# A change to a kernel

A Trainium2 kernel in raw Bass for eight cores. Each change is traced through the code before it is run; then its result is given, and at the end why.

## The inputs

The reference program's inputs, by name, type and shape, before any split over the cores:

~~~text
L0_attn_x: float32 [32, 512, 256]
L0_attn_ln_w: float32 [256]
L0_attn_ln_b: float32 [256]
L0_attn_w_xproj: float32 [256, 192]
L0_attn_w_dt: float32 [64, 256]
L0_attn_b_dt: float32 [256]
L0_attn_A_log: float32 [256, 64]
L0_attn_Dp: float32 [256]
L0_attn_w_out: float32 [256, 256]
L0_ffn_Win: float32 [256, 64]
L0_ffn_bin_: float32 [64]
L0_ffn_W1: float32 [64, 16]
L0_ffn_b1: float32 [64, 16]
L0_ffn_W2: float32 [64, 16]
L0_ffn_b2: float32 [64]
L0_ffn_Wout: float32 [64, 256]
L0_ffn_bout: float32 [256]
~~~

## The kernel

This version passes the check below. Parts that the changes do not touch are left out, as marked.

~~~python
import concourse.bass as bass
from concourse import mybir
from contextlib import ExitStack
F32 = mybir.dt.float32
BF16 = mybir.dt.bfloat16
ALU = mybir.AluOpType
ACT = mybir.ActivationFunctionType
AX = mybir.AxisListType
class Signal:
    def __init__(self, handle, per_tile, tiles):
        self.handle, self.per_tile, self.tiles = handle, per_tile, tiles
class Step:
    setup = None
    def __init__(self, r):
        self.r = r
    def of(self, signal, tile, count=None):
        per = signal.per_tile
        value = min(per * (self.r + tile) + (per if count is None else count), per * signal.tiles)
        return (signal.handle, value) if value > 0 else (self.setup.handle, 1)
def build(nc, x, per_row, x_proj, dt_proj, out_proj, bout, out, NS, M, INNER):
    TOKENS, D = x.shape
    P = 128
    H2 = D // P
    RANK = dt_proj.shape[0] - 1
    SEQ = 512
    TILES = TOKENS // P
    TC = 64
    CHUNKS = TOKENS // TC
    SEQ_TILES = SEQ // P
    G = 4
    QD = P // G
    QT = TC // G
    PARTS = 3 * H2
    TERMS = 3 * PARTS
    W = TC + 1
    UNITS = 8
    UC = P // UNITS
    NK = INNER // 2
    EPS = 1e-5
    WEIGHT_LOADS = 4
    LEAD, LAG = 3, 2
    RING = 5
    C_RING = 4
    STATS_X, NORM_X, TURN_LN, SCALE_X = 0, 3, 6, 6
    PROJECT_DT_B, PROJECT_C, SUM_DT, TAKE_T = 12, 14, 15, 15
    EXP_T, SUM_U, LN_U, RECIP_U, TURN_DX_FIRST, TURN_DX = 0, 1, 2, 3, 4, 9
    FIRST_INPUTS = (3, 3, 4, 5, 7, 9, 11, 12)
    Y_TURN, PLACE_C = 2, 3
    MIX, ADD_X = (14, 15), 14
    LAST_Y_PARTS, LAST_Y_SUM = 2, (8, 11)
    LAST_Y, LAST_MIX, LAST_TILE = 4, 6, {7: (0, 1), 8: (2, 3), 10: (4, 5)}
    NORM_X1, TURN_X1, COPY_X1, SUM_S, HIDDEN = 0, 3, 3, 4, (4, 5, 6, 7)
    SUM_G, BIAS_G, SUM_F, ADD_X1 = (8, 9), 9, 10, 10
    assert H2 * NS == P and H2 * M == P and UC * TC == 1024
    ctx = ExitStack()
    with ctx:
        def sb(name, shape, dt=F32):
            return ctx.enter_context(nc.sbuf_tensor(name, shape, dt))
        def sig(name, per_tile=1):
            return Signal(ctx.enter_context(nc.semaphore(name)), per_tile, TILES)
        delta_dram = nc.dram_tensor("delta_parts", (TILES, PARTS, P * P), BF16, kind="Internal").ap()
        dx_dram = nc.dram_tensor("dx_parts", (TILES, PARTS, P * P), BF16, kind="Internal").ap()
        b_dram = nc.dram_tensor("b_parts", (TILES, PARTS, P * P), BF16, kind="Internal").ap()
        a_dram = nc.dram_tensor("a_parts", (1, PARTS, P * P), BF16, kind="Internal").ap()
        state = sb("state", [P, 2, P, W])
        decay = sb("decay", [P, 4, UC, W])
        a_rows = sb("a_rows", [P, QD, P], BF16)
        b_rows = sb("b_rows", [P, 2, QT, P], BF16)
        delta_rows = sb("delta_rows", [P, 2, G, QD // 2, TC], BF16)
        dx_rows = sb("dx_rows", [P, 2, G, QT, P], BF16)
        c_cols = sb("c_cols", [P, 2, TC, 32])
        x_in = sb("x_in", [P, D])
        x_ln = sb("x_ln", [P, D])
        x_hat = sb("x_hat", [P, D])
        xn_t = sb("xn_t", [P, 2, H2, P])
        xd_t = sb("xd_t", [P, RING, H2, P])
        sp_t = sb("sp_t", [P, H2, P])
        sp_ln = sb("sp_ln", [P, H2, P])
        sp_e = sb("sp_e", [P, H2, P])
        sp_u = sb("sp_u", [P, H2, P])
        sp_c = sb("sp_c", [P, H2, P])
        sp_r = sb("sp_r", [P, H2, P])
        delta_parts = sb("delta_parts_sb", [P, 3, H2, P], BF16)
        dx_parts = sb("dx_parts_sb", [P, H2, 3, P], BF16)
        b_parts = sb("b_parts_sb", [P, 3, H2, P], BF16)
        c_t = sb("c_t", [P, C_RING, P])
        dtr_t = sb("dtr_t", [RANK + 1, P])
        y_tok = sb("y_tok", [P, P])
        z_t = sb("z_t", [P, H2, P])
        x_res = sb("x_res", [P, D])
        x1 = sb("x1", [P, D])
        x1_ln = sb("x1_ln", [P, D])
        x1_t = sb("x1_t", [P, H2, P])
        hidden = sb("hidden", [P, NK, P])
        g_t = sb("g_t", [P, P])
        y_out = sb("y_out", [P, D])
        stats = sb("stats", [P, 3, 6])
        moments = sb("moments", [P, 3, 2])
        rstd = sb("rstd", [P, 3, 2])
        x_rec = sb("x_rec", [P, 1])
        wdt_sb = sb("wdt_sb", [RANK + 1, D])
        bout_sb = sb("bout_sb", [1, D])
        ones_row = sb("ones_row", [1, P])
        ident = sb("ident", [P, P])
        minus_ident = sb("minus_ident", [P, P], BF16)
        w2_diag = sb("w2_diag", [P, NK, M])
        g_bias = sb("g_bias", [P, 1])
        hidden_bias = sb("hidden_bias", [P, NK])
        def parts_of(packed, shapes):
            views, at = [], 0
            for a, b in shapes:
                views.append(packed[:, at:at + a * b].rearrange("p (a b) -> p a b", a=a))
                at += a * b
            assert at == packed.shape[1]
            return views
# ... lines 116 to 121 left out
        wout_sb, win_sb, fout_sb = parts_of(out_proj_sb, ((H2, D), (H2, P), (1, D)))
        minus_half = sb("minus_half", [P, 2])
        def ps(name, shape):
            return ctx.enter_context(nc.psum_tensor(name, shape, F32))
        exponent_ps = ps("exponent_ps", [P, 1024])
        input_ps = ps("input_ps", [P, 1024])
        y_ps = ps("y_ps", [P, 512])
        tr_ps = ps("tr_ps", [P, 512])
        proj_ps = ps("proj_ps", [P, 512])
        post_ps = ps("post_ps", [P, 512])
        (per_row_loaded, weights_loaded, ident_zeroed, ident_made, rows_zeroed, a_rows_zeroed, c_zeroed,
         setup_dve, setup_act, setup_done, a_split, a_written, a_loaded, ffn_setup, ffn_biased, diag_made,
         ffn_ready) = (
            sig(name, 0) for name in (
                "per_row_loaded", "weights_loaded", "ident_zeroed", "ident_made", "rows_zeroed", "a_rows_zeroed",
                "c_zeroed", "setup_dve", "setup_act", "setup_done", "a_split", "a_written", "a_loaded", "ffn_setup",
                "ffn_biased", "diag_made", "ffn_ready"))
        exponent_filled = sig("exponent_filled", 16)
        decay_made = sig("decay_made", 16)
        input_filled = sig("input_filled", 16)
        input_placed = sig("input_placed", 16)
        scanned = sig("scanned", 16)
        carried = sig("carried", 4)
        c_placed = sig("c_placed", 4)
        y_summed = sig("y_summed", 2)
        y_copied = sig("y_copied", 2)
        y_turned = sig("y_turned", 2)
        z_made = sig("z_made", 2)
        b_written = sig("b_written", 64)
        delta_written = sig("delta_written", 32)
# ... lines 152 to 159 left out
        xn_made = sig("xn_made", 4)
# ... lines 161 to 176 left out
        mixed = sig("mixed")
# ... lines 178 to 189 left out
        def is_tile(j):
            return 0 <= j < TILES
        def is_chunk(c):
            return 0 <= c < CHUNKS
        def slot_before(st, k, s):
            if s > 0:
                return st, k, s - 1
            return (st, 0, UNITS - 1) if k else (Step(st.r - 1), 1, UNITS - 1)
        def first_chunk(st, k):
            return 2 * st.r + k + 1 == 0
        def first_input_ps(s):
            return exponent_ps if s % 2 == 0 else input_ps
        def last_chunk(st, k):
            return 2 * st.r + k == CHUNKS - 1
        def exponent_of(st, k, s):
            return input_ps if last_chunk(st, k) and s % 2 else exponent_ps
        def first_units(st, slot):
            return [u for u in range(UNITS) if st.r == -1 and FIRST_INPUTS[u] == slot]
        def y_slot(st, k, after):
            return UNITS * k + after if st.r < TILES or k == 0 else LAST_Y + after // 2
        def mix_slot(st, h):
            return MIX[h] if st.r < TILES else LAST_MIX
        def add_x_slot(st):
            return ADD_X if st.r < TILES else LAST_MIX
        def post_of(st, tile):
            return post_ps if st.r + tile < TILES - 1 else input_ps[:, 512:]
        def x1_of(st, tile):
            return x1 if st.r + tile < TILES - 1 else x_in
        def run_finish(finish, st, slot):
            if st.r > TILES and slot in sum(LAST_TILE.values(), ()):
                return
            finish(st, slot)
            for s in LAST_TILE.get(slot, ()) if st.r == TILES else ():
                finish(Step(TILES + 1), s)
        def run_steps(step):
            for i in range(-LEAD, TILES + LAG):
                step(Step(i))
        def every_part_thrice(dram):
            return dram.unsqueeze(1).broadcast_to([PARTS, 3, dram.shape[1]])
        def all_parts_thrice(dram):
            return dram.unsqueeze(0).broadcast_to([3, PARTS, dram.shape[1]])
        def token_group(dram, g):
            return dram[:, g * 2 * QT * P:(g + 1) * 2 * QT * P].rearrange("r (q c) -> q r c", c=P)
        OLD = LEAD - 1
        def softplus_rest_of_u(eng, st):
            eng.wait_ge(*st.of(u_made, OLD))
            eng.scalar_tensor_tensor(sp_c[:, :, :], sp_u[:, :, :], 1.0, sp_e[:, :, :], ALU.subtract, ALU.subtract)\
               .then_inc(softplus_steps.handle, 1)
# ... lines 238 to 248 left out
        def split(eng, st, rest, parts, signal):
            eng.tensor_copy(parts[0], rest).then_inc(signal.handle, 1)
            eng.wait_ge(*st.of(signal, OLD, 1))
            eng.tensor_tensor(rest, rest, parts[0], ALU.subtract).then_inc(signal.handle, 1)
            eng.wait_ge(*st.of(signal, OLD, 2))
            eng.tensor_copy(parts[1], rest).then_inc(signal.handle, 1)
            eng.wait_ge(*st.of(signal, OLD, 3))
            eng.tensor_tensor(parts[2], rest, parts[1], ALU.subtract).then_inc(signal.handle, 1)
        def split_delta(eng, st):
            eng.wait_ge(*st.of(softplus_steps, OLD))
            eng.wait_ge(*st.of(delta_written, OLD - 1))
            split(eng, st, sp_t[:, :, :], [delta_parts[:, a, :, :] for a in range(3)], delta_split)
        def dx_slot(st):
            return TURN_DX_FIRST if st.r + OLD == 0 else TURN_DX
        def dx_in_psum(h=None):
            if h is None:
                return proj_ps[:, 0:D].rearrange("p (h g q) -> p h q g", h=H2, g=G)
            return proj_ps[:, h * P:(h + 1) * P]
        def b_in_psum():
            return proj_ps[:, P:P + NS]
# ... lines 269 to 271 left out
        def _(sp):
            sp.dma_start(x_in[:, :], x[0:P, :]).then_inc(x_loaded.handle, 16)
            sp.dma_start(per_row_sb[:, :], per_row).then_inc(per_row_loaded.handle, 16)
            loads = [sp.dma_start(dst, src).then_inc(weights_loaded.handle, 16) for dst, src in (
                (x_proj_sb[:, :], x_proj), (wdt_sb[:, :], dt_proj), (out_proj_sb[:, :], out_proj),
                (bout_sb[:, :], bout))]
# ... lines 278 to 289 left out
            def load_delta(st, k, half):
                if not is_chunk(2 * st.r + k):
                    return
                sp.wait_ge(*st.of(exponent_filled, 0, 8 * (k - 1) + 4 * (half + 1)))
                for g in range(G):
                    lo = k * P * TC + (g * QD + half * (QD // 2)) * TC
                    sp.dma_start(delta_rows[32 * g:32 * g + TERMS, half, g, :, :].rearrange("p q t -> p (q t)"),
                                 every_part_thrice(delta_dram[st.r, :, lo:lo + QD // 2 * TC])
                                 ).then_inc(delta_loaded[half].handle, 16)
# ... lines 299 to 318 left out
            def write_b(st):
                sp.wait_ge(*st.of(b_split, 2))
                for g in range(G):
                    sp.dma_start(token_group(b_dram[st.r + 2], g),
                                 b_parts[g:P:G, :, :, :].rearrange("p a h c -> p (a h) c")
                                 ).then_inc(b_written.handle, 16)
            def write_delta(st):
                sp.wait_ge(*st.of(delta_split, 2))
                for k in range(2):
                    sp.dma_start(
                        delta_dram[st.r + 2, :, k * P * TC:(k + 1) * P * TC].rearrange("r (p t) -> p r t", t=TC),
                        delta_parts[:, :, :, k * TC:(k + 1) * TC].rearrange("p a h t -> p (a h) t")
                    ).then_inc(delta_written.handle, 16)
            def write_dx(st):
                sp.wait_ge(*st.of(dx_split, 2))
                for g in range(G):
                    sp.dma_start(token_group(dx_dram[st.r + 2], g),
                                 dx_parts[g:P:G, :, :, :].rearrange("p h a c -> p (h a) c")
                                 ).then_inc(dx_written.handle, 16)
            def load_x(tile):
                sp.dma_start(x_in[:, :], x[tile * P:(tile + 1) * P, :]).then_inc(x_loaded.handle, 16)
            def step(st):
                r = st.r
                first = r == -1
                load_delta(st, 1, 0)
                if first:
                    sp.wait_ge(rows_zeroed.handle, 1)
                else:
                    load_b(st, 0)
                load_dx(st, 0)
                if first:
                    sp.wait_ge(*st.of(delta_written, 1))
                    for half in range(2):
                        load_delta(Step(0), 0, half)
                load_delta(st, 1, 1)
                if is_tile(r + LEAD + 1):
                    sp.wait_ge(*st.of(normed, LEAD, 1))
                    load_x(r + LEAD + 1)
                if r == -LEAD:
                    load_a()
                    write_b(Step(-2))
                if is_tile(r - 1):
                    sp.wait_ge(*st.of(x1_steps, -2, 1))
                    sp.dma_start(x_res[:, :], x[(r - 1) * P:r * P, :]).then_inc(res_loaded.handle, 16)
                load_b(st, 1)
                load_dx(st, 1)
                if is_tile(r - 2):
                    sp.wait_ge(*st.of(out_made, -2))
                    sp.dma_start(out[(r - 2) * P:(r - 1) * P, :], y_out[:, :]).then_inc(out_stored.handle, 16)
                if not first:
                    sp.wait_ge(*st.of(delta_written, 1))
                    load_delta(Step(r + 1), 0, 0)
                if r == -2:
                    load_b(Step(-1), 0)
                    write_dx(st)
                    write_delta(st)
                elif is_tile(r + 2):
                    write_dx(st)
                    write_delta(st)
                if r > -LEAD and is_tile(r + LEAD):
                    write_b(Step(r + 1))
                if not first:
                    load_delta(Step(r + 1), 0, 1)
            run_steps(step)
# ... lines 383 to 385 left out
        def _(pe):
            mm = pe.matmul
            pe.wait_ge(setup_done.handle, 1)
            pe.wait_ge(weights_loaded.handle, 16 * WEIGHT_LOADS)
            def exponent(st, k, s):
                pe.wait_ge(*st.of(decay_made, 0, 8 * k + s - (1 if last_chunk(st, k) and s > 0 else 0)))
                if last_chunk(st, k) and s == 1:
                    pe.wait_ge(*st.of(input_placed, 0))
                if st.r == 0 and k == 0 and s == 0:
                    pe.wait_ge(*st.of(input_placed, 0, 8))
                if s % 4 == 0:
                    pe.wait_ge(*st.of(delta_loaded[s // 4], 0, 64 * (k + 1)))
                for q in range(4 * s, 4 * s + 4):
                    last = mm(exponent_of(st, k, s)[:, (q % 4) * G * TC:(q % 4 + 1) * G * TC], a_rows[:, q, :],
                              delta_rows[:, s // 4, :, q % (QD // 2), :], start=True, stop=True)
                last.then_inc(exponent_filled.handle, 1)
            def scan_input(st, k, s):
                kn = (k + 1) % 2
                filled = first_input_ps(s) if first_chunk(st, k) else input_ps
                pe.wait_ge(*st.of(input_placed, 0, 8 * (k + 1) + s - (1 if first_chunk(st, k) else 0)))
                if s == 0:
                    pe.wait_ge(*st.of(rows_loaded[kn], k))
                for n in range(2):
                    q = 2 * s + n
                    last = mm(filled[:, n * 512:(n + 1) * 512], b_rows[:, kn, q, :],
                              dx_rows[:, kn, :, q, :], start=True, stop=True)
                last.then_inc(input_filled.handle, 1)
            def last_y_sum(st, part):
                units, channels = UNITS // LAST_Y_PARTS, P // LAST_Y_PARTS
                ch = slice(part * channels, (part + 1) * channels)
                pe.wait_ge(*st.of(c_placed, 0))
                pe.wait_ge(*st.of(decay_made, 0))
                pe.wait_ge(*st.of(scanned, 0, UNITS + (part + 1) * units))
                for q in range(QT):
                    for g in range(G):
                        t = QT * g + q
                        last = mm(input_ps[32 * g:32 * g + 32, ch], c_cols[:, 1, t, :], state[:, 1, ch, 1 + G * q + g],
                                  start=(q == 0), stop=(q == QT - 1))
                if part == LAST_Y_PARTS - 1:
                    last.then_inc(y_summed.handle, 1)
            def turn_y(st, k):
                pe.wait_ge(*st.of(y_copied, 0, k - 1))
                if k == 0:
                    pe.wait_ge(*st.of(t_taken, LEAD - 1))
                else:
                    pe.wait_ge(*st.of(xn_made, LEAD))
                pe.transpose(tr_ps[:, 0:P], y_tok[:, :], ident[:, :]).then_inc(y_turned.handle, 1)
            def y_sum(st, k, s):
                kp = (k + 1) % 2
                if s == 0:
                    pe.wait_ge(*st.of(c_placed, 0, 2 * k))
                    pe.wait_ge(*st.of(y_copied, 0, k - 1))
                    pe.wait_ge(*st.of(scanned, 0, 8 * k))
                for n in range(2):
                    for g in range(G):
                        t = QT * g + 2 * s + n
                        last = mm(y_ps[32 * g:32 * g + 32, 0:P], c_cols[:, kp, t, :], state[:, kp, :, 1 + G * (2 * s + n) + g],
                                  start=(s == 0 and n == 0), stop=(s == UNITS - 1 and n == 1))
                if s == UNITS - 1:
                    last.then_inc(y_summed.handle, 1)
            def step(st):
                r = st.r
                if r == 0:
                    pe.wait_ge(a_loaded.handle, 16 * G)
                if r == LAG:
                    pe.wait_ge(ffn_ready.handle, 1)
                for k in range(2):
                    for s in range(UNITS):
                        if is_chunk(2 * r + k):
                            exponent(st, k, s)
                        before, kb, sb = slot_before(st, k, s)
                        if is_chunk(2 * before.r + kb - 1) and before.r < TILES:
                            y_sum(before, kb, sb)
                        for part in range(LAST_Y_PARTS):
                            if UNITS * (2 * r + k) + s == LAST_Y_SUM[part] + UNITS * (CHUNKS - 1):
                                last_y_sum(Step(TILES - 1), part)
                        if is_chunk(2 * before.r + kb + 1) and not first_chunk(before, kb):
                            scan_input(before, kb, sb)
                        for c in range(2):
                            if UNITS * k + s == y_slot(st, c, Y_TURN) and is_chunk(2 * r + c - 2):
                                turn_y(st, c)
                        for unit in first_units(st, UNITS * k + s):
                            scan_input(st, 1, unit)
                        prepare(st, UNITS * k + s)
                        run_finish(finish, st, UNITS * k + s)
            def prepare(st, slot):
                r = st.r
                if slot == TURN_LN and is_tile(r + LEAD):
                    pe.wait_ge(*st.of(normed, LEAD))
                    pe.wait_ge(*st.of(z_made, 0, -1))
                    pe.wait_ge(*st.of(t_taken, LEAD - 1))
                    for h in range(H2):
                        pe.transpose(tr_ps[:, h * P:(h + 1) * P], x_ln[:, h * P:(h + 1) * P], ident[:, :])
                    for h in range(H2):
                        last = pe.transpose(tr_ps[:, (2 + h) * P:(3 + h) * P], x_hat[:, h * P:(h + 1) * P],
                                            ident[:, :])
                    last.then_inc(x_turned.handle, 1)
                if slot == PROJECT_DT_B and is_tile(r + LEAD):
                    pe.wait_ge(*st.of(xn_made, LEAD))
                    pe.wait_ge(*st.of(dx_split, LEAD - 1))
                    for h in range(H2):
                        last = mm(proj_ps[0:RANK, 0:P], wx_sb[:, h, 0:RANK], xn_t[:, (r + LEAD) % 2, h, :],
                                  start=(h == 0), stop=(h == H2 - 1))
                    for h in range(H2):
                        last = mm(proj_ps[:, P:P + NS], xn_t[:, (r + LEAD) % 2, h, :], wx_sb[:, h, RANK:RANK + NS],
                                  start=(h == 0), stop=(h == H2 - 1))
                    last.then_inc(projected.handle, 1)
                for a in range(2):
                    if slot == PROJECT_DT_B + 1 + a and is_tile(r + LEAD):
                        pe.wait_ge(*st.of(b_split, LEAD, a + 1))
                        mm(b_in_psum(), minus_ident[:, :], b_parts[:, a, 0, 0:NS], start=False, stop=True,
                           skip_group_check=True)\
                            .then_inc(b_rest.handle, 1)
                if slot == PROJECT_C and is_tile(r + LEAD):
                    for h in range(H2):
                        last = mm(proj_ps[:, 2 * P:3 * P], wc_sb[:, h, :], xn_t[:, (r + LEAD) % 2, h, :],
                                  start=(h == 0), stop=(h == H2 - 1))
                    last.then_inc(projected.handle, 1)
                if slot == SUM_DT and is_tile(r + LEAD):
                    pe.wait_ge(*st.of(proj_copied, LEAD, 1))
                    pe.wait_ge(*st.of(z_made, 0, 0))
                    for h in range(H2):
                        last = mm(tr_ps[:, h * P:(h + 1) * P], wdt_sb[:, h * P:(h + 1) * P], dtr_t[:, :],
                                  start=True, stop=True)
                    last.then_inc(dt_summed.handle, 1)
                for a in range(2):
                    if is_tile(r + OLD) and slot == dx_slot(st) + 1 + a:
                        pe.wait_ge(*st.of(dx_split, OLD, a + 1))
                        for h in range(H2):
                            last = mm(dx_in_psum(h), minus_ident[:, :],
                                      dx_parts[:, h, a, :].rearrange("p (q g) -> p g q", g=G), start=False,
                                      stop=True, skip_group_check=True)
                        last.then_inc(dx_rest.handle, 1)
                if is_tile(r + OLD) and slot == dx_slot(st):
                    pe.wait_ge(*st.of(softplus_steps, LEAD - 1))
                    pe.wait_ge(*st.of(proj_copied, LEAD - 1))
                    for h in range(H2):
                        last = mm(dx_in_psum(h), sp_e[:, h, :], ident[:, :], start=(h == 0), stop=True, is_transpose=True,
                                  skip_group_check=True)
                    last.then_inc(dx_turned.handle, 1)
            def finish(st, slot):
                r = st.r
                for h in range(H2):
                    if slot == mix_slot(st, h) and is_tile(r - 1):
                        pe.wait_ge(*st.of(z_made, -1))
                        if r < TILES:
                            pe.wait_ge(*st.of(out_made, -2))
# ... lines 533 to 551 left out
                if slot in SUM_G:
# ... lines 553 to 555 left out
                    for n in range(at, at + part):
                        half = n % 2
                        last = mm(post[half * M:(half + 1) * M, 2 * P:3 * P], w2_diag[:, n, :], hidden[:, n, :],
                                  start=(n < 2), stop=(n >= NK - 2))
                    if slot == SUM_G[-1]:
                        last.then_inc(g_summed.handle, 1)
                if slot == SUM_F:
                    pe.wait_ge(*st.of(g_made, -2))
                    mm(post[:, 0:D], g_t[:, :], fout_sb[:, 0, :], start=True, stop=False)
                    mm(post[:, 0:D], ones_row[:, :], bout_sb[:, :], start=False, stop=True)\
                        .then_inc(f_summed.handle, 1)
            run_steps(step)
        @block.scalar
        def _(act):
# ... lines 570 to 573 left out
            def place_input(st, k, s, filled):
                act.wait_ge(*st.of(input_filled, 0, 8 * (k + 1) + s + 1))
                if s == UNITS - 1:
                    act.wait_ge(*st.of(carried, 0, 2 * k + 2))
                act.activation(state[:, (k + 1) % 2, :, 1 + 2 * G * s:1 + 2 * G * (s + 1)],
                               filled[:, :].rearrange("p (t d) -> p d t", t=2 * G),
                               ACT.Copy).then_inc(input_placed.handle, 1)
            def step(st):
                r = st.r
                for k in range(2):
                    for s in range(UNITS):
                        if is_chunk(2 * r + k):
                            act.wait_ge(*st.of(exponent_filled, 0, 8 * k + s + 1))
                            act.wait_ge(*st.of(scanned, 0, 8 * k + s + 1 - 4))
                            act.activation(decay[:, s % 4, :, 1:W],
                                           exponent_of(st, k, s)[:, :].rearrange("p (d t) -> p d t", t=TC),
                                           ACT.Exp).then_inc(decay_made.handle, 1)
                        before, kb, sb = slot_before(st, k, s)
                        if is_chunk(2 * before.r + kb + 1) and not first_chunk(before, kb):
                            place_input(before, kb, sb, input_ps)
                        slot = UNITS * k + s
                        for unit in first_units(st, slot):
                            place_input(st, 1, unit, first_input_ps(unit))
                        if slot == TAKE_T and is_tile(r + LEAD):
                            act.wait_ge(*st.of(dt_summed, LEAD))
                            act.wait_ge(*st.of(delta_split, LEAD - 1))
                            for to, f in ((sp_ln, ACT.Abs), (sp_t, ACT.Relu)):
                                act.activation(to[:, :, :], tr_ps[:, 0:D].rearrange("p (h t) -> p h t", h=H2), f)\
                                   .then_inc(t_taken.handle, 1)
                        if slot == EXP_T and is_tile(r + LEAD - 1):
                            act.wait_ge(*st.of(t_taken, LEAD - 1))
                            act.wait_ge(*st.of(dx_turned, LEAD - 2))
                            act.activation(sp_e[:, :, :], sp_ln[:, :, :], ACT.Exp, scale=-1.0)\
                               .then_inc(e_made.handle, 1)
                        if slot == SUM_U and is_tile(r + LEAD - 1):
                            act.wait_ge(*st.of(e_made, LEAD - 1))
                            act.activation(sp_u[:, :, :], sp_e[:, :, :], ACT.Identity, bias=1.0).then_inc(u_made.handle, 1)
                        if slot == LN_U and is_tile(r + LEAD - 1):
                            act.wait_ge(*st.of(u_made, LEAD - 1))
                            act.activation(sp_ln[:, :, :], sp_u[:, :, :], ACT.Ln).then_inc(ln_made.handle, 1)
                        if slot == RECIP_U and is_tile(r + LEAD - 1):
                            act.wait_ge(*st.of(ln_made, LEAD - 1))
                            act.activation(sp_r[:, :, :], sp_ln[:, :, :], ACT.Exp, scale=-1.0)\
                               .then_inc(r_made.handle, 1)
                        split_parts(st, slot)
                        run_finish(feed_forward, st, slot)
            def split_parts(st, slot):
                for a in range(3):
                    if is_tile(st.r + OLD) and slot == dx_slot(st) + a:
                        if a == 0:
                            act.wait_ge(*st.of(dx_turned, OLD))
                            act.wait_ge(*st.of(dx_written, OLD - 1))
                        else:
                            act.wait_ge(*st.of(dx_rest, OLD, a))
                        act.activation(dx_parts[:, :, a, :].rearrange("p h (q g) -> p h q g", g=G), dx_in_psum(),
                                       ACT.Copy).then_inc(dx_split.handle, 1)
                    if is_tile(st.r + LEAD) and slot == PROJECT_DT_B + a:
                        if a == 0:
                            act.wait_ge(*st.of(projected, LEAD, 1))
                            act.activation(dtr_t[0:RANK, :], proj_ps[0:RANK, 0:P], ACT.Copy)\
                               .then_inc(proj_copied.handle, 1)
                            act.wait_ge(*st.of(b_written, LEAD - 1))
                            act.wait_ge(a_written.handle, 16 * H2)
                        else:
                            act.wait_ge(*st.of(b_rest, LEAD, a))
                        if a == 2:
                            act.wait_ge(*st.of(projected, LEAD))
                        blocks = b_parts[:, a, :, :].rearrange("p h (b c) -> p (h b) c", c=NS)
                        act.activation(blocks[:, 0:2 * H2:3, :], b_in_psum().unsqueeze(1).broadcast_to([P, H2, NS]),
                                       ACT.Copy).then_inc(b_split.handle, 1)
                if is_tile(st.r + LEAD) and slot == PROJECT_C:
                    act.wait_ge(*st.of(c_placed, LEAD - C_RING))
                    act.activation(c_t[:, (st.r + LEAD) % C_RING, :], proj_ps[:, 2 * P:3 * P], ACT.Copy)\
                       .then_inc(proj_copied.handle, 1)
            def feed_forward(st, slot):
# ... lines 649 to 651 left out
                if slot == COPY_X1:
                    act.wait_ge(*st.of(x1_turned, -2))
                    act.activation(x1_t[:, :, :], post[:, 0:D].rearrange("p (h t) -> p h t", h=H2), ACT.Copy)\
                       .then_inc(x1_copied.handle, 1)
                if slot == BIAS_G:
# ... lines 657 to 662 left out
                at = HIDDEN.index(slot) * part
                act.wait_ge(ffn_biased.handle, 1)
                act.wait_ge(*st.of(s_summed, -2))
                act.wait_ge(*st.of(g_summed, -3))
# ... lines 667 to 671 left out
        def _(dve):
            def made(signal):
                count = [0]
                def then(op):
                    count[0] += 1
                    op.then_inc(signal.handle, 1)
                    dve.wait_ge(signal.handle, count[0])
                return then
# ... lines 680 to 687 left out
            dve.wait_ge(ident_made.handle, 1)
            dve.tensor_scalar(minus_ident[:, :], ident[:, :], -1.0, None, ALU.mult).then_inc(setup_done.handle, 1)
            def split_a():
                dve.wait_ge(setup_act.handle, 1)
# ... lines 692 to 698 left out
                            then(dve.tensor_tensor(sp_e[:, h, 0:NS], sp_e[:, h, 0:NS], part, ALU.subtract))
                dve.engine_nop().then_inc(a_split.handle, 1)
            def ffn_constants():
                then = made(ffn_setup)
                then(dve.tensor_scalar(hidden_bias[:, :], by_pair[:, 0, :], b2_bin[:, 0, 1:2], None, ALU.mult))
                then(dve.tensor_tensor(hidden_bias[:, :], hidden_bias[:, :], by_pair[:, 1, :], ALU.add))
                then(dve.tensor_copy(g_bias[0:M, :], b2_bin[0:M, 0, 0:1]))
                dve.engine_nop().then_inc(ffn_biased.handle, 1)
            def step(st):
                r = st.r
                for k in range(2):
                    for s in range(UNITS):
                        for c in range(2):
                            if UNITS * k + s == y_slot(st, c, 0) and is_chunk(2 * r + c - 2):
                                copy_y(st, c)
                        if is_chunk(2 * r + k):
                            dve.wait_ge(*st.of(decay_made, 0, 8 * k + s + 1))
                            if s == 0:
                                dve.wait_ge(*st.of(input_placed, 0, 8 * k + 8))
                            if s % 4 == 0:
                                dve.wait_ge(*st.of(carried, 0, 2 * k + 1 + s // 4))
                            stretch = state[:, k, UC * s:UC * (s + 1), :].rearrange("p d t -> p (d t)")
                            dve.tensor_tensor_scan(stretch, decay[:, s % 4, :, :].rearrange("p d t -> p (d t)"),
                                                   stretch, 0.0, ALU.mult, ALU.add).then_inc(scanned.handle, 1)
                        for c in range(2):
                            if UNITS * k + s == y_slot(st, c, Y_TURN + 1) and is_chunk(2 * r + c - 2):
                                make_z(st, c)
                        if s == PLACE_C:
                            place_c(st, k)
                        prepare(st, UNITS * k + s)
                        run_finish(finish, st, UNITS * k + s)
                if r == -1:
                    ffn_constants()
                    dve.wait_ge(c_zeroed.handle, 1)
            def copy_y(st, k):
                dve.wait_ge(*st.of(y_summed, 0, k - 1))
                dve.wait_ge(*st.of(y_turned, 0, k - 2))
                sums = y_ps if 2 * st.r + k - 2 < CHUNKS - 1 else input_ps
                dve.tensor_copy(y_tok[:, :].rearrange("p (g q) -> p g q", g=G),
                                sums[:, 0:P].rearrange("p (q g) -> p g q", g=G)).then_inc(y_copied.handle, 1)
            def make_z(st, k):
                dve.wait_ge(*st.of(y_turned, 0, k - 1))
                dve.wait_ge(*st.of(mixed, -2))
                tokens = slice(k * TC, (k + 1) * TC)
                dve.tensor_tensor(z_t[:, :, tokens].rearrange("p h (q g) -> p h q g", g=G),
                                  tr_ps[:, 0:P].rearrange("p (g q h) -> p h q g", g=G, h=H2),
                                  xd_t[:, (st.r - 1) % RING, :, tokens].rearrange("p h (q g) -> p h q g", g=G),
                                  ALU.add).then_inc(z_made.handle, 1)
            def place_c(st, k):
                if not is_chunk(2 * st.r + k):
                    return
                dve.wait_ge(*st.of(y_summed, 0, k - 1))
                dve.wait_ge(*st.of(proj_copied, 0))
                for h in range(H2):
                    rows = slice(h * NS, (h + 1) * NS)
                    dst = c_cols[rows, k, :, :].rearrange("p (g q) c -> p g (q c)", g=G)
                    dve.tensor_copy(dst[:, :, h:h + 34 * (QT - 1) + 1:34],
                                    c_t[rows, st.r % C_RING, k * TC:(k + 1) * TC]
                                    .rearrange("p (q g) -> p g q", g=G)).then_inc(c_placed.handle, 1)
            def prepare(st, slot):
                r = st.r
                if r == -LEAD and slot == NORM_X + 1:
                    split_a()
                if is_tile(r + OLD) and slot == SUM_U + 1:
                    softplus_rest_of_u(dve, st)
                if is_tile(r + OLD) and slot == (RECIP_U if r < 0 else RECIP_U + 1):
                    softplus_sum(dve, st)
                if r + OLD == 0 and slot == TURN_DX_FIRST + 1:
                    split_delta(dve, st)
                if not is_tile(r + LEAD):
                    return
                if slot == STATS_X:
                    dve.wait_ge(*st.of(x_loaded, LEAD))
                    dve.bn_stats(stats[:, 0, :], x_in[:, :]).then_inc(stats_made.handle, 1)
                    dve.wait_ge(*st.of(stats_made, LEAD, 1))
                    dve.bn_aggr(moments[:, 0, :], stats[:, 0, :]).then_inc(stats_made.handle, 1)
                    dve.wait_ge(*st.of(stats_made, LEAD, 2))
                    dve.tensor_scalar(rstd[:, 0, 0:1], moments[:, 0, 1:2], EPS, None, ALU.add)\
                       .then_inc(stats_made.handle, 1)
                    dve.wait_ge(*st.of(stats_made, LEAD, 3))
                    dve.reciprocal(x_rec[:, :], rstd[:, 0, 0:1]).then_inc(stats_made.handle, 1)
                    dve.wait_ge(*st.of(stats_made, LEAD, 4))
                    dve.tensor_scalar(rstd[:, 0, 1:2], x_rec[:, :], moments[:, 0, 1:2], EPS, ALU.mult, ALU.add)\
                       .then_inc(stats_made.handle, 1)
                if slot == NORM_X:
                    dve.wait_ge(*st.of(rstd_made, LEAD))
                    dve.wait_ge(*st.of(x_turned, LEAD - 1))
                    dve.tensor_scalar(x_ln[:, :], x_in[:, :], moments[:, 0, 0:1], rstd[:, 1, 0:1],
                                      ALU.subtract, ALU.mult).then_inc(normed.handle, 1)
                    dve.wait_ge(*st.of(normed, LEAD, 1))
                    dve.tensor_scalar(x_hat[:, :], x_ln[:, :], rstd[:, 1, 1:2], None, ALU.mult)\
                       .then_inc(normed.handle, 1)
                if slot == SCALE_X:
                    dve.wait_ge(*st.of(x_turned, LEAD))
                    dve.wait_ge(*st.of(softplus_steps, LEAD - 2))
                    for h in range(H2):
                        dve.tensor_scalar(xd_t[:, (r + LEAD) % RING, h, :], tr_ps[:, h * P:(h + 1) * P],
                                          by_half[:, 2, h:h + 1], None, ALU.mult).then_inc(xn_made.handle, 1)
                    for h in range(H2):
                        dve.tensor_scalar(xn_t[:, (r + LEAD) % 2, h, :], tr_ps[:, (2 + h) * P:(3 + h) * P],
                                          by_half[:, 0, h:h + 1], by_half[:, 1, h:h + 1],
                                          ALU.mult, ALU.add).then_inc(xn_made.handle, 1)
# ... lines 801 to 828 left out
        def _(pool):
            pool.memset(ident[:, :], 0.0).then_inc(ident_zeroed.handle, 1)
            pool.wait_ge(ident_zeroed.handle, 1)
            pool.affine_select(out=ident[:, :], in_=ident[:, :], compare_op=ALU.not_equal, fill=1.0, base=0,
                               pattern=[[-1, P]], channel_multiplier=1).then_inc(ident_made.handle, 1)
            for half in range(2):
                pool.memset(state[:, 0, 64 * half:64 * (half + 1), 0], 0.0).then_inc(carried.handle, 1)
            pool.memset(decay[:, :, :, 0], 0.0)
            pool.memset(b_rows[:, :, :, :].rearrange("p k q c -> p (k q c)").bitcast(F32), 0.0)
            pool.wait_ge(setup_done.handle, 1)
            def carry(st, k, half):
                c = 2 * st.r + k
                if not (is_chunk(c) and is_chunk(c + 1)):
                    return
                ch = slice(64 * half, 64 * (half + 1))
                pool.wait_ge(*st.of(scanned, 0, 8 * k + 4 * (half + 1)))
                dst = state[:, (k + 1) % 2, ch, 0]
                if k == 1 and st.r % SEQ_TILES == SEQ_TILES - 1:
                    pool.memset(dst, 0.0).then_inc(carried.handle, 1)
                else:
                    pool.tensor_copy(dst, state[:, k, ch, W - 1]).then_inc(carried.handle, 1)
            def w2_diagonals():
                last = w2_diag[:, NK - 1, :]
                pool.tensor_tensor(last, ident[:, 0:M], ident[:, M:2 * M], ALU.add).then_inc(diag_made.handle, 1)
                pool.wait_ge(diag_made.handle, 1)
                for n in range(NK):
                    op = pool.tensor_scalar(w2_diag[:, n, :], last, by_pair[:, 2, n:n + 1], None, ALU.mult)
                op.then_inc(ffn_ready.handle, 1)
            def zero_rows():
                for z in (delta_rows[:, :, :, :, :].rearrange("p k g q t -> p (k g q t)").bitcast(F32),
                          dx_rows[:, :, :, :, :].rearrange("p k g q c -> p (k g q c)").bitcast(F32)):
                    last = pool.memset(z, 0.0)
                last.then_inc(rows_zeroed.handle, 1)
            def step(st):
                r = st.r
                new = is_tile(r + LEAD)
                old = is_tile(r + LEAD - 1) and r + LEAD - 1 > 0
                if is_tile(r - 2):
                    pool.wait_ge(*st.of(x1_steps, -2))
                    pool.tensor_tensor(rstd[:, 2, 1:2], rstd[:, 2, 0:1], minus_half[:, 0:1], ALU.pow)\
                        .then_inc(x1_rstd.handle, 1)
                if new:
                    pool.wait_ge(*st.of(stats_made, LEAD))
                    pool.tensor_tensor(rstd[:, 1, :], rstd[:, 0, :], minus_half[:, :], ALU.pow)\
                        .then_inc(rstd_made.handle, 1)
                if r == -LEAD:
                    zero_rows()
                if r == -LEAD + 1:
                    pool.memset(c_cols[:, :, :, :], 0.0).then_inc(c_zeroed.handle, 1)
                    w2_diagonals()
                carry(st, 0, 0)
                if old:
                    split_delta(pool, st)
                carry(st, 0, 1)
                carry(st, 1, 0)
                carry(st, 1, 1)
            run_steps(step)
def kernel(L0_attn_x, L0_attn_ln_w, L0_attn_ln_b, L0_attn_w_xproj, L0_attn_w_dt, L0_attn_b_dt, L0_attn_A_log,
           L0_attn_Dp, L0_attn_w_out, L0_ffn_Win, L0_ffn_bin_, L0_ffn_W1, L0_ffn_b1, L0_ffn_W2, L0_ffn_b2,
           L0_ffn_Wout, L0_ffn_bout):
    import numpy as np
    import concourse.bacc as bacc
    from concourse.bass_utils import run_bass_kernel_spmd
    def halves(v):
        return np.asarray(v).reshape(2, 128).T
    def inner_pairs(v):
        m, inner = v.shape
        return np.asarray(v).reshape(m, inner // 2, 2).transpose(2, 0, 1)
# ... lines 897 to 900 left out
    def by_rows(w):
        w = np.asarray(w)
        return w.reshape(2, 128, -1).transpose(1, 0, 2).reshape(128, -1)
    def twice(w):
        return np.concatenate([w, w])
    def doubled(w):
        w = np.asarray(w).reshape(2, 128, 1, -1).transpose(1, 0, 2, 3)
        return np.concatenate([w, w], axis=2).reshape(128, -1)
# ... lines 909 to 927 left out
    args = [nc.dram_tensor(name, v.shape, mybir.dt.from_np(v.dtype), kind="ExternalInput").ap()
            for name, v in inputs[0].items()]
    args.append(nc.dram_tensor("out", x_cores[0].shape, F32, kind="ExternalOutput").ap())
# ... lines 931 to 934 left out
~~~

## The check

Each version is built for the chip and then run in the instruction-level simulator with its race detector on. The run must end, and the outputs must be finite and agree with the reference within bounds. A version can fail by a data race, a semaphore race, a deadlock, NaN or inf, wrong values, a read of memory that it has not written, or a refusal by the build. The simulator fills memory that was never written with NaN and refuses most reads of bytes that still belong to an earlier tile.

## Change 1, to the kernel above

~~~diff
--- before.py
+++ after.py
@@ -33,6 +33,9 @@
     PARTS = 3 * H2
     TERMS = 3 * PARTS
     W = TC + 1
+    QUAD = 4
+    QUADS = TC // (G * QUAD)
+    C_STEP = 32 + 2 * QUAD
     UNITS = 8
     UC = P // UNITS
     NK = INNER // 2
@@ -68,7 +71,8 @@
         b_rows = sb("b_rows", [P, 2, QT, P], BF16)
         delta_rows = sb("delta_rows", [P, 2, G, QD // 2, TC], BF16)
         dx_rows = sb("dx_rows", [P, 2, G, QT, P], BF16)
-        c_cols = sb("c_cols", [P, 2, TC, 32])
+        c_cols = sb("c_cols", [P, 2, G, QUADS * C_STEP])
+        turn_y_by = sb("turn_y_by", [P, QUAD, H2, TC // QUAD])
         x_in = sb("x_in", [P, D])
         x_ln = sb("x_ln", [P, D])
         x_hat = sb("x_hat", [P, D])
@@ -85,7 +89,7 @@
         b_parts = sb("b_parts_sb", [P, 3, H2, P], BF16)
         c_t = sb("c_t", [P, C_RING, P])
         dtr_t = sb("dtr_t", [RANK + 1, P])
-        y_tok = sb("y_tok", [P, P])
+        y_tok = sb("y_tok", [P, QUAD * P])
         z_t = sb("z_t", [P, H2, P])
         x_res = sb("x_res", [P, D])
         x1 = sb("x1", [P, D])
@@ -131,11 +135,11 @@
         post_ps = ps("post_ps", [P, 512])
         (per_row_loaded, weights_loaded, ident_zeroed, ident_made, rows_zeroed, a_rows_zeroed, c_zeroed,
          setup_dve, setup_act, setup_done, a_split, a_written, a_loaded, ffn_setup, ffn_biased, diag_made,
-         ffn_ready) = (
+         ffn_ready, y_turn_ready) = (
             sig(name, 0) for name in (
                 "per_row_loaded", "weights_loaded", "ident_zeroed", "ident_made", "rows_zeroed", "a_rows_zeroed",
                 "c_zeroed", "setup_dve", "setup_act", "setup_done", "a_split", "a_written", "a_loaded", "ffn_setup",
-                "ffn_biased", "diag_made", "ffn_ready"))
+                "ffn_biased", "diag_made", "ffn_ready", "y_turn_ready"))
         exponent_filled = sig("exponent_filled", 16)
         decay_made = sig("decay_made", 16)
         input_filled = sig("input_filled", 16)
@@ -410,17 +414,20 @@
                     last = mm(filled[:, n * 512:(n + 1) * 512], b_rows[:, kn, q, :],
                               dx_rows[:, kn, :, q, :], start=True, stop=True)
                 last.then_inc(input_filled.handle, 1)
+            def quad_of(k, q, g):
+                first = 1 + QUAD * (G * q + g)
+                return state[:, k, :, first:first + QUAD].rearrange("p d m -> p m d")
             def last_y_sum(st, part):
                 units, channels = UNITS // LAST_Y_PARTS, P // LAST_Y_PARTS
                 ch = slice(part * channels, (part + 1) * channels)
                 pe.wait_ge(*st.of(c_placed, 0))
                 pe.wait_ge(*st.of(decay_made, 0))
                 pe.wait_ge(*st.of(scanned, 0, UNITS + (part + 1) * units))
-                for q in range(QT):
+                for q in range(QUADS):
                     for g in range(G):
-                        t = QT * g + q
-                        last = mm(input_ps[32 * g:32 * g + 32, ch], c_cols[:, 1, t, :], state[:, 1, ch, 1 + G * q + g],
-                                  start=(q == 0), stop=(q == QT - 1))
+                        sums = input_ps[32 * g:32 * g + 32, 0:QUAD * P].rearrange("p (m d) -> p m d", m=QUAD)
+                        last = mm(sums[:, :, ch], c_cols[:, 1, g, 32 * q:32 * (q + 1)], quad_of(1, q, g)[:, :, ch],
+                                  start=(q == 0), stop=(q == QUADS - 1))
                 if part == LAST_Y_PARTS - 1:
                     last.then_inc(y_summed.handle, 1)
             def turn_y(st, k):
@@ -429,24 +436,32 @@
                     pe.wait_ge(*st.of(t_taken, LEAD - 1))
                 else:
                     pe.wait_ge(*st.of(xn_made, LEAD))
-                pe.transpose(tr_ps[:, 0:P], y_tok[:, :], ident[:, :]).then_inc(y_turned.handle, 1)
+                pe.wait_ge(*st.of(z_made, 0, k - 2))
+                for m in range(QUAD):
+                    turned = tr_ps[:, 0:P].rearrange("p (h q m) -> p m h q", h=H2, m=QUAD)
+                    last = mm(turned[:, m, :, :], y_tok[:, m * P:(m + 1) * P], turn_y_by[:, m, :, :],
+                              start=True, stop=True)
+                last.then_inc(y_turned.handle, 1)
             def y_sum(st, k, s):
                 kp = (k + 1) % 2
+                if s % 2:
+                    return
                 if s == 0:
                     pe.wait_ge(*st.of(c_placed, 0, 2 * k))
                     pe.wait_ge(*st.of(y_copied, 0, k - 1))
                     pe.wait_ge(*st.of(scanned, 0, 8 * k))
-                for n in range(2):
-                    for g in range(G):
-                        t = QT * g + 2 * s + n
-                        last = mm(y_ps[32 * g:32 * g + 32, 0:P], c_cols[:, kp, t, :], state[:, kp, :, 1 + G * (2 * s + n) + g],
-                                  start=(s == 0 and n == 0), stop=(s == UNITS - 1 and n == 1))
-                if s == UNITS - 1:
+                q = s // 2
+                for g in range(G):
+                    last = mm(y_ps[32 * g:32 * g + 32, :], c_cols[:, kp, g, 32 * q:32 * (q + 1)], quad_of(kp, q, g),
+                              start=(q == 0), stop=(q == QUADS - 1))
+                if q == QUADS - 1:
                     last.then_inc(y_summed.handle, 1)
             def step(st):
                 r = st.r
                 if r == 0:
                     pe.wait_ge(a_loaded.handle, 16 * G)
+                if r == LAG - 1:
+                    pe.wait_ge(y_turn_ready.handle, 1)
                 if r == LAG:
                     pe.wait_ge(ffn_ready.handle, 1)
                 for k in range(2):
@@ -615,8 +630,18 @@
                             act.wait_ge(*st.of(ln_made, LEAD - 1))
                             act.activation(sp_r[:, :, :], sp_ln[:, :, :], ACT.Exp, scale=-1.0)\
                                .then_inc(r_made.handle, 1)
+                        for c in range(2):
+                            if slot == y_slot(st, c, 0) and is_chunk(2 * st.r + c - 2):
+                                copy_y(st, c)
                         split_parts(st, slot)
                         run_finish(feed_forward, st, slot)
+            def copy_y(st, k):
+                act.wait_ge(*st.of(y_summed, 0, k - 1))
+                act.wait_ge(*st.of(y_turned, 0, k - 2))
+                sums = y_ps if 2 * st.r + k - 2 < CHUNKS - 1 else input_ps
+                act.activation(y_tok[:, :].rearrange("p (m g q) -> p m g q", m=QUAD, g=G),
+                               sums[:, 0:QUAD * P].rearrange("p (m q g) -> p m g q", m=QUAD, g=G),
+                               ACT.Copy).then_inc(y_copied.handle, 1)
             def split_parts(st, slot):
                 for a in range(3):
                     if is_tile(st.r + OLD) and slot == dx_slot(st) + a:
@@ -708,9 +733,6 @@
                 r = st.r
                 for k in range(2):
                     for s in range(UNITS):
-                        for c in range(2):
-                            if UNITS * k + s == y_slot(st, c, 0) and is_chunk(2 * r + c - 2):
-                                copy_y(st, c)
                         if is_chunk(2 * r + k):
                             dve.wait_ge(*st.of(decay_made, 0, 8 * k + s + 1))
                             if s == 0:
@@ -730,19 +752,12 @@
                 if r == -1:
                     ffn_constants()
                     dve.wait_ge(c_zeroed.handle, 1)
-            def copy_y(st, k):
-                dve.wait_ge(*st.of(y_summed, 0, k - 1))
-                dve.wait_ge(*st.of(y_turned, 0, k - 2))
-                sums = y_ps if 2 * st.r + k - 2 < CHUNKS - 1 else input_ps
-                dve.tensor_copy(y_tok[:, :].rearrange("p (g q) -> p g q", g=G),
-                                sums[:, 0:P].rearrange("p (q g) -> p g q", g=G)).then_inc(y_copied.handle, 1)
             def make_z(st, k):
                 dve.wait_ge(*st.of(y_turned, 0, k - 1))
                 dve.wait_ge(*st.of(mixed, -2))
                 tokens = slice(k * TC, (k + 1) * TC)
-                dve.tensor_tensor(z_t[:, :, tokens].rearrange("p h (q g) -> p h q g", g=G),
-                                  tr_ps[:, 0:P].rearrange("p (g q h) -> p h q g", g=G, h=H2),
-                                  xd_t[:, (st.r - 1) % RING, :, tokens].rearrange("p h (q g) -> p h q g", g=G),
+                dve.tensor_tensor(z_t[:, :, tokens], tr_ps[:, 0:P].rearrange("p (h t) -> p h t", h=H2),
+                                  xd_t[:, (st.r - 1) % RING, :, tokens],
                                   ALU.add).then_inc(z_made.handle, 1)
             def place_c(st, k):
                 if not is_chunk(2 * st.r + k):
@@ -751,10 +766,10 @@
                 dve.wait_ge(*st.of(proj_copied, 0))
                 for h in range(H2):
                     rows = slice(h * NS, (h + 1) * NS)
-                    dst = c_cols[rows, k, :, :].rearrange("p (g q) c -> p g (q c)", g=G)
-                    dve.tensor_copy(dst[:, :, h:h + 34 * (QT - 1) + 1:34],
+                    dst = c_cols[rows, k, :, :].rearrange("p g (q c) -> p g q c", c=C_STEP)
+                    dve.tensor_copy(dst[:, :, :, h:h + 2 * QUAD - 1:2],
                                     c_t[rows, st.r % C_RING, k * TC:(k + 1) * TC]
-                                    .rearrange("p (q g) -> p g q", g=G)).then_inc(c_placed.handle, 1)
+                                    .rearrange("p (q g m) -> p g q m", g=G, m=QUAD)).then_inc(c_placed.handle, 1)
             def prepare(st, slot):
                 r = st.r
                 if r == -LEAD and slot == NORM_X + 1:
@@ -851,6 +866,11 @@
                 last = w2_diag[:, NK - 1, :]
                 pool.tensor_tensor(last, ident[:, 0:M], ident[:, M:2 * M], ALU.add).then_inc(diag_made.handle, 1)
                 pool.wait_ge(diag_made.handle, 1)
+                for m in range(QUAD):
+                    rows_of = ident[:, :].rearrange("p (g q m h) -> p m h q g", g=G, q=QUADS, m=QUAD)
+                    op = pool.tensor_copy(turn_y_by[:, m, :, :].rearrange("p h (q g) -> p h q g", g=G),
+                                          rows_of[:, m, :, :, :])
+                op.then_inc(y_turn_ready.handle, 1)
                 for n in range(NK):
                     op = pool.tensor_scalar(w2_diag[:, n, :], last, by_pair[:, 2, n:n + 1], None, ALU.mult)
                 op.then_inc(ffn_ready.handle, 1)
~~~

### Trace

1. The hunks, in order.
   - Constants: QUAD=4, QUADS=64/(4·4)=4, C_STEP=32+8=40.
   - Buffers: `c_cols` becomes [128,2,4,160], `turn_y_by` [128,4,2,16] is new, and `y_tok` grows to [128,512].
   - Semaphore `y_turn_ready` is new.
   - PE: `quad_of` is new. `last_y_sum` writes 512 columns of `input_ps`. `turn_y` is four matmuls into `tr_ps[:, 0:128]` plus a `z_made` wait. `y_sum` runs on even s over the whole `y_ps` bank. The wait for `y_turn_ready` is at `r == LAG - 1`.
   - `copy_y` moves from DVE to ACT.
   - `make_z` and `place_c` get new access patterns.
   - Pool fills `turn_y_by`.

2. `c_cols` geometry: does each 32-column block hold the right C values? The write is `dst[:, :, :, h:h + 2 * QUAD - 1:2]`, at column 40q+2m+h. PE reads columns 32q..32q+31, so the offset inside a block is 8q+2m+h: q=0 gives 0..7, q=1 gives 8..15, q=3 gives 120..127, which is 96+24..31. The last read column is 127 of 160. The source token is 16q+4g+m, and `quad_of` starts at state column 1+4(4q+g), so the tokens agree. The other columns were zeroed by `pool.memset(c_cols[:, :, :, :], 0.0)`, and DVE waits `c_zeroed` before the first placement. Sound.

3. Accumulation: output row 32g+8q+2m+h, column (m',d) holds C of token m times the state of token m'; only m=m' is wanted. Each g lies in its own 32-partition quadrant, q=0 starts and q=3 stops, and 4·128=512 fp32 values fill one bank. The Trainium skill's PSUM page says that groups in different quadrants are independent. In `last_y_sum`, part 1's start clears the bits of part 0's finished sums but not their data, by the same page, and nothing adds to part 0 afterwards. The sums survive.

4. State hazard: `y_sum` at s=0 now reads tokens 0..15, which belong to units 0 and 1; at s=6 it reads units 6 and 7. `scan_input(before, kb, sb)` follows `y_sum` on PE, and ACT places a unit only after `input_filled`. Matmuls start and complete in program order by the skill's tensor engine page, so reading a unit early never collides with its overwrite. All of the chunk is scanned by the wait `scanned, 0, 8 * k` at s=0.

5. The selector: `turn_y_by[p,m,h,4q+g]` copies `ident` at column 32g+8q+2m+h, exactly the row from step 3. Is it filled before first use? The first `turn_y` is at r=1 (chunk 0, slot 2). LAG is 2, so the wait is also at r=1, at the step's start. Pool increments on the last of four copies. A core serves the same partitions of each copy and completes its shares in order. Pool writes it at r=-2 and needs only `ident`. It closes.

6. `turn_y` output column is h·64+4(4q+g)+m, the natural token order, and `make_z` reads "(h t)" with natural `xd_t` tokens. The four matmuls with start=True write disjoint columns with no accumulation, so clearing bits does no harm. The added wait `z_made, 0, k - 2` needs 2r+k-2, the previous chunk's z, which DVE makes earlier. Token order holds.

7. `copy_y` on ACT: could ACT and PE block each other? For r=1, k=0 it needs `y_summed` 1. PE gives that for chunk 0 at before=(0,1), sb=6, reached in slot 15 of r=0. ACT asks at slot 0 of r=1, so no cycle appears. The copy's `y_turned` wait is 0 for that first trip and 2r-1 for k=1. For the final chunk at r=TILES, parts run in PE slots 0 and 3 and the copy is in slot 4; it reads `input_ps`. PE refills `y_ps` only after `y_copied`, so the bank is not shared in time. DVE no longer touches `y_ps`; `make_z` still waits `y_turned`, and the removed waits travelled to ACT.

8. Operands of that copy. Destination: `y_tok` "p (m g q) -> p m g q" gives [128,4,4,32]. Source: "p (m q g) -> p m q g", m=4, g=4, gives [128,4,32,4]. The removed line used "p (q g) -> p g q" for the source, with equal shapes. Here the shapes differ although both count 512 elements. Walked in order, the source is flat 0..511 and the destination is flat 0..511: a straight copy, without the q/g interchange.

9. Is the interchange still needed? `exponent` places column (g,t) of unit row q, so state channel 4q+g holds channel g·32+q (`g * QD` in `load_delta`). The dx path agrees: `dx_in_psum()` "(h g q)" is written to `dx_parts` "(q g)". So state channel 1 is natural channel 32. The old copy sent sums column 1 to `y_tok` column 32. The new one sends it to column 1, and column 4 (natural 1) stays at 4.

10. Does later code undo this? `turn_y` uses `y_tok[:, m * P:(m + 1) * P]` as the stationary operand, so output partition equals `y_tok` column. `make_z` adds `xd_t`, whose partitions are natural channels, since `x_ln[:, h * P:(h + 1) * P]` is transposed straight. The new `make_z` changes only free dimensions, and `turn_y_by` acts on rows (tokens and halves). Nothing restores the channels: partition 1 gets y of channel 32 plus x of channel 1. Of 128 channels per half, only those with 4q+g = 32g+q keep their place. Everything stays finite.

11. Space: `c_cols` falls from 16384 to 5120 bytes per partition, `y_tok` gains 1536 and `turn_y_by` takes 512, so the total shrinks. The fp32 PSUM reads and SBUF writes of the ACT copy are legal for that engine.

12. Weighing. The orders and waits hold. The certain fault is the missing channel interchange in `copy_y`. If the builder compares operand shapes, [4,4,32] against [4,32,4] is refused at build and is met first; the printed lines do not settle that. If it only counts elements, as an engine streaming both patterns would, the output is finite and wrong for every tile. The forecast is wrong values, with refusal by the build as the alternative.

Verdict before the run: it gives wrong values (chance of passing: 4 in 100).

### Result

The version passed the check. It also gave the right result on a Trainium2 chip.

## Why change 1 passed

A near version failed with a data race:

~~~text
PsumBankConflict: PSUM bank conflict (core 0): PE WRITE(tr_ps) and the earlier DVE READ(tr_ps) both use PSUM bank 5, partitions 0-31, and nothing orders them: the earlier instruction is DVE instruction #915 and engine PE is only synchronized with DVE instructions through #914.
Prior Instruction I-9115 : DVE TensorTensor wait:S[mixed]>=15 out=[dt.float32@z_t_set:[[256, 128], [128, 2], [1, 64]]] in=[dt.float32@tr_ps_set:[[512, 128], [1, 128]], dt.float32@xd_t_set:[[1280, 128], [128, 2], [1, 64]]] op=AluOpType.add  update:S[z_made]++1
[cut]
~~~

From that version to this one (the hunks that bear on the fault; 7 others are left out):

~~~diff
--- before.py
+++ after.py
@@ -436,4 +437,5 @@
                 else:
                     pe.wait_ge(*st.of(xn_made, LEAD))
+                pe.wait_ge(*st.of(z_made, 0, k - 2))
                 for m in range(QUAD):
                     turned = tr_ps[:, 0:P].rearrange("p (h q m) -> p m h q", h=H2, m=QUAD)
~~~

The place most likely to break is `tr_ps`, where `turn_y` writes the columns that `make_z` still reads. Before the change, `copy_y` stood on DVE. Each copy followed the preceding chunk's `make_z` on that FIFO queue, so PE's wait on `y_copied` also covered that read. On ACT the copy no longer does so.

While chunks run, PE still learns of DVE's progress indirectly, through `scanned` and `decay_made`. At `st.r == TILES` those chains have ended. For `k == 0`, `make_z` stands in slot 3. For `k == 1`, the copy is in slot 4 and `turn_y` in slot 5, and its `xn_made` wait is capped at a value already reached. The line that orders the pair is `pe.wait_ge(*st.of(z_made, 0, k - 2))`; for k = 1 it asks for 2r-1.

The near version lacks that line. Its message names a PE write and a DVE add reading `tr_ps`, in bank 5, partitions 0-31. The DVE add waits `S[mixed]>=15`, which by `st.of(mixed, -2)` fits r = 16, so the pair is likely this tail pair. The rule is the message's and the PSUM skill page's: two engines on one bank and quadrant need a semaphore order.

The trace in hindsight. Step 8 went wrong. It gives the source view as "p (m q g) -> p m q g", but the printed line is `sums[:, 0:QUAD * P].rearrange("p (m q g) -> p m g q", m=QUAD, g=G)`. Both sides therefore have shape [4,4,32], and the copy puts sums column 4q+g into `y_tok` column 32g+q within each m. That is the interchange step 9 rightly asks for.

Step 9's last sentence, which has the new copy leave columns 1 and 4 in place, step 10's wrong channels, and step 12's fault and refusal alternative fall with it; the passing version has none of these. Comparing the line with the removed `"p (q g) -> p g q"` would have shown this.

Step 7 says the removed waits travelled to ACT, but not that a DVE program order was lost. Step 6 checked only the count of the added `z_made` wait, without asking what it replaces or trying the tail at r = TILES.

To carry over. When a copy moves to another engine, list the orders its old queue position gave, and check each in the tail steps where other waits are already met. Reread a rearrange string character by character before building a wrong-values finding on it.
